# A change to a kernel

A Trainium2 kernel in raw Bass. Each change is traced through the code before it is run; then its result is given, and at the end why.

## The inputs

The reference program's inputs, by name, type and shape:

~~~text
x: float32 [8, 512, 256]
ctx_512: float32 [8, 1024, 128]
L0_attn_conv_w: float32 [256, 1, 3, 3]
L0_attn_pe_w: float32 [256, 256]
L0_attn_qkv_w: float32 [768, 256]
L0_attn_out_w: float32 [256, 256]
L0_xattn_Wk: float32 [256, 256]
L0_xattn_bk: float32 [256]
L0_xattn_Wq: float32 [256, 256]
L0_xattn_bq: float32 [256]
L0_xattn_Wv: float32 [256, 256]
L0_xattn_bv: float32 [256]
L0_xattn_Wck: float32 [128, 256]
L0_xattn_bck: float32 [256]
L0_xattn_Wcq: float32 [256, 256]
L0_xattn_bcq: float32 [256]
L0_xattn_Wcv: float32 [128, 256]
L0_xattn_bcv: float32 [256]
L0_xattn_Wp: float32 [256, 256]
L0_xattn_bp: float32 [256]
L0_ffn_signatures_raw: float32 [64, 256]
L0_ffn_knot_values: float32 [8]
L0_ffn_temperature: float32 [1]
L0_ffn_compress_w1: float32 [256, 64]
L0_ffn_compress_b1: float32 [64]
L0_ffn_compress_w2: float32 [64, 2]
L0_ffn_compress_b2: float32 [2]
L0_ffn_spline_w1: float32 [64, 2, 16]
L0_ffn_spline_b1: float32 [64, 16]
L0_ffn_spline_w2: float32 [64, 16, 1]
L0_ffn_spline_b2: float32 [64, 1]
L0_ffn_directions: float32 [64, 256]
L0_ffn_norm_gamma: float32 [256]
L0_ffn_norm_beta: float32 [256]
L0_ffn_output_scale: float32 [1]
~~~

## The kernel

This version passes the check below. Parts that the changes do not touch are left out, as marked.

~~~python
import concourse.bass as bass
from concourse import mybir
from collections import namedtuple
from contextlib import ExitStack
class Steps:
    def __init__(self, sem, per_batch, b):
        self.sem, self.per_batch, self.b, self.n = sem, per_batch, b, 0
    def mark(self, instruction):
        instruction.then_inc(self.sem, 1)
        self.n += 1
    def wait(self, engine):
        engine.wait_ge(self.sem, self.b * self.per_batch + self.n)
    def end(self):
        assert self.n == self.per_batch, (self.n, self.per_batch)
def decoder_layer(nc, x, xT, ctxT, conv_w, peT, qkT, vT, outT, Wk, bk, Wq, bq, Wv, bv, Wck, bck, Wcq, bcq,
# ... lines 16 to 22 left out
    B, S, D = x.shape
    CC, SC = ctxT.shape[1:]
    H, HD, P = 16, 16, 128
    KD = D // P
    NT = S // P
    NC = SC // P
    RH = S // H
    TILES = signatures.shape[0]
    CL, TPC = 8, TILES // 8
    NK = knots.shape[0]
    HID = cw1.shape[1]
    G = sw1.shape[2]
    SCALE = 1.0 / HD ** 0.5
    GW, GH = 32, 4
# ... lines 37 to 39 left out
    ST = CL + TILES
# ... lines 41 to 44 left out
    TABLE = T_B2 + 1
    PARAMS = TABLE - D
    SELF, CROSS = 0, 1
    STEPS = NT + NC
# ... lines 49 to 51 left out
    ALL_STEPS = HG * STEPS
    RING, EXP_RING = 4, 4
    BURST = 4
# ... lines 55 to 78 stand in the diff
    FFN_STEPS = 70
    SIG_STEPS = 24
    ctx = ExitStack()
    with ctx:
        def sb(name, shape, dt=fp32):
            return ctx.enter_context(nc.sbuf_tensor(name, shape, dt))
        def sem(name):
            return ctx.enter_context(nc.semaphore(name))
        conv_sb = sb("conv_sb", [P, KD, 3])
        pe_sb = sb("pe_sb", [P, KD, D])
        qk_sb, v_sb = sb("qk_sb", [P, KD, 2 * D]), sb("v_sb", [P, KD, D])
        out_sb = sb("out_sb", [P, KD, D])
# ... lines 91 to 105 left out
        cw1_sb, cb1_col = sb("cw1_sb", [P, KD, HID]), sb("cb1_col", [HID, 1])
        cw2_sb, cb2_row = sb("cw2_sb", [HID, 2]), sb("cb2_row", [P, 2])
        table = sb("table", [TILES, TABLE])
        ident, identb = sb("ident", [P, P]), sb("identb", [P, P], bf16)
# ... lines 110 to 114 left out
        comp = sb("comp", [P, NT, 2])[:]
# ... lines 116 to 120 left out
        x_res = sb("x_res", [P, NT, D])
        r_sb = sb("r_sb", [P, NT, D])
        y_sb = sb("y_sb", [P, NT, D])
        v_nat = sb("v_nat", [P, NT, D], bf16)
        qk_nat = sb("qk_nat", [P, NT, 2, CHUNKS, GW], bf16)
        o1T = sb("o1T", [P, KD, S], bf16)
        v1 = sb("v1", [P, H, 4, GW], bf16)
        q_1, k_1 = sb("q_1", [P, HG, S], bf16), sb("k_1", [P, HG, S], bf16)
        xs = sb("xs", [P, KD, S])
        q_s, k_s, q_c = sb("q_s", [P, HG, S]), sb("k_s", [P, HG, S]), sb("q_c", [P, HG, S])
        k_c = sb("k_c", [P, HG, SC])
        v_flat = sb("v_flat", [P, STEPS * H * (HD + 1) + GW - HD - 1])
        v_all = v_flat[:, 0:STEPS * H * (HD + 1)].rearrange("p (t h j) -> p t h j", t=STEPS, h=H)
# ... lines 134 to 141 stand in the diff
        masked = sb("masked", [P, GH, S], bf16)
        stats, mv = sb("stats", [P, 4, NT, 6]), sb("mv", [P, 4, NT, 2])
        ln_var, ln_r = sb("ln_var", [P, 4, NT]), sb("ln_r", [P, 4, NT])
        s1 = work[:, 0:2048].bitcast(bf16).rearrange("p (a t n) -> p a t n", a=2, t=NT)
        e1 = work[:, 2048:2048 + 1024 * E1_SLOTS].bitcast(bf16).rearrange("p (a t n) -> p a t n", a=E1_SLOTS, t=NT)
        p1T = work[:, 2048 + 1024 * E1_SLOTS:2048 + 2048 * E1_SLOTS].bitcast(bf16).rearrange("p (a t j n) -> p a t j n", a=E1_SLOTS, t=NT, j=4)
# ... lines 148 to 174 left out
        hT = sig_work[:].rearrange("p a d -> p (a d)")
        expertT = work[0:TILES, (PT_SLOTS - 1) * GH * S:(PT_SLOTS - 1) * GH * S + S]
        bank = ctx.enter_context(nc.psum_tensor("bank", [P, 8, 512], fp32))
        def bankb(i, n=1):
            return bank[:, i:i + n, :].rearrange("p a n -> p (a n)").bitcast(bf16)
        waited = {e: sem(f"waited_{n}") for n, e in (("pe", nc.tensor), ("dve", nc.vector), ("pool", nc.gpsimd), ("sp", nc.sync))}
        w_first, w_in, pad_ready = (sem(n) for n in ("w_first", "w_in", "pad_ready"))
        x_in, xn_in, ctx_in = sem("x_in"), sem("xn_in"), sem("ctx_in")
        const_ready, init_step = sem("const_ready"), sem("init_step")
        sig_tr, sig_ready = sem("sig_tr"), sem("sig_ready")
        dve_step, ffn_step = sem("dve_step"), sem("ffn_step")
        conv_step, conv_done = sem("conv_step"), sem("conv_done")
# ... lines 187 to 193 stand in the diff
        ex_mm, ex_evac, qk_cast, v_cast = (sem(n) for n in ("ex_mm", "ex_evac", "qk_cast", "v_cast"))
        x_tr, x_evac, y_tr, y_evac = (sem(n) for n in ("x_tr", "x_evac", "y_tr", "y_evac"))
        out_mm, res_done, wp_mm = sem("out_mm"), sem("res_done"), sem("wp_mm")
        ln_stats, ln_var_in, ln_rstd, ln_done = ([sem(f"{n}{k}") for k in range(4)] for n in ("ln_stats", "ln_var", "ln_rstd", "ln_done"))
        pj_mm, pj_evac = sem("pj_mm"), sem("pj_evac")
        ck_mm, ck_evac = sem("ck_mm"), sem("ck_evac")
        vj_mm, vj_evac = sem("vj_mm"), sem("vj_evac")
        slot_in, slot_out = sem("slot_in"), sem("slot_out")
# ... lines 202 to 208 stand in the diff
        out_dma = sem("out_dma")
        def own_wait(engine):
            engine.sem_inc(waited[engine], 1)
# ... lines 212 to 214 left out
        weights = [(wck_sb[:], Wck), (bck_col[:], bck), (out_sb[:], wide(outT)), (wq_sb[:], wide(Wq)), (wk_sb[:], wide(Wk)), (wv_sb[:], wide(Wv)),
# ... lines 216 to 231 left out
        PAIRS, CTX_PAIRS = (NT + NC) // 2, NC // 2
# ... lines 233 to 280 left out
        def last_exp(at):
            return max(n for n in range(FIRST_LATE, ALL_SCORES) if LATE_EXP_BANKS[(n - FIRST_LATE) % len(LATE_EXP_BANKS)] == at)
        def transposed(b, h):
            per_batch = len(range(h % E1_SLOTS, BY_DMA, E1_SLOTS))
            return (b * per_batch + h // E1_SLOTS + 1) * 16
        block = ctx.enter_context(nc.Block())
        @block.sync
        def _(sp):
            sp.sem_inc(out_dma, FIRST)
            def load_x(b):
                sp.wait_ge(conv_done, FIRST + b * KD)
# ... lines 292 to 300 stand in the diff
                    own_wait(nc.sync)
                sp.dma_start(p1T[:, h % E1_SLOTS].rearrange("p t j n -> p (t j) n"),
                             e1[:, h % E1_SLOTS].rearrange("p t n -> p (t n)"), transpose=True).then_inc(p1T_in[h % E1_SLOTS], 16)
            def load_context(b):
                sp.wait_ge(vj_mm, FIRST + b * PAIRS)
                own_wait(nc.sync)
                sp.wait_ge(ck_mm, FIRST + b * CTX_UNITS)
                own_wait(nc.sync)
                sp.dma_start(ctx_sb[:], ctxT[b]).then_inc(ctx_in, 16)
            def load_residual(b, prev):
                if prev:
                    sp.wait_ge(ln_done[1], b * NT)
# ... lines 313 to 428 left out
        def _(act):
            def y_features(j, dst, c):
                act.wait_ge(y_tr, c * 2 + j + 1)
                nc.scalar.copy(dst[:].rearrange("p k n -> p (k n)"), bank[:, 5:7, :].rearrange("p a n -> p (a n)")).then_inc(y_evac, 1)
            def gate_exps(c):
                act.wait_ge(route_mm, c + 1)
                nc.scalar.activation(gates.rearrange("p (t n) -> p t n", t=NT), bank[:, 7, 0:NT * ST].rearrange("p (t n) -> p t n", t=NT)[:, :, 0:CL],
                                     ACT.Exp, scale=temp[:, 2:3]).then_inc(gate_exp, 1)
            def local_exps(c):
                act.wait_ge(sel_ready, c + 1)
# ... lines 439 to 445 stand in the diff
            def first_qk(b, i):
                e = QK_AT[i]
                act.wait_ge(ex_mm, b * EXTRAS + e + 1)
                nc.scalar.copy(qk_nat[:, i, :, :, 0:HD], bank[:, EXTRA_BANKS[e], :].rearrange("p (a c j) -> p a c j", a=2, j=HD)).then_inc(qk_cast, 1)
            def first_v(b):
                for i in range(2):
                    act.wait_ge(ex_mm, b * EXTRAS + V_AT + i + 1)
                    nc.scalar.copy(v_nat[:, 2 * i:2 * i + 2, :].rearrange("p a n -> p (a n)"),
                                   bank[:, EXTRA_BANKS[V_AT + i], :]).then_inc(v_cast, 1)
            def batch(b, prev=True, ahead=True):
                uses, base, c = all_uses[prev], uses_before(b, prev), b - 1
                def exp1(h):
                    if h >= E1_SLOTS:
# ... lines 459 to 471 stand in the diff
                    n = b * (H - BY_DMA) + h - BY_DMA
                    act.wait_ge(tile_tr, n * NT + NT)
                    nc.scalar.copy(p1T[:, h % E1_SLOTS, 2:4].rearrange("p t j n -> p (t j n)"), bankb(1)).then_inc(tile_act, 1)
                def out1(k):
                    act.wait_ge(o1_mm, b * H + 8 * (k + 1))
                    nc.scalar.copy(o1T[:, k, :], bank[:, PV1_BANKS[k], :]).then_inc(o1_copied, 1)
                def features():
                    for k in range(KD):
                        act.wait_ge(x_tr, b * KD + k + 1)
                        nc.scalar.copy(featB[:, k, :], bank[:, k, :]).then_inc(x_evac, 1)
                def context_key(e):
                    u, i = e // 2, 2 * (e // 4) + e % 2
                    half = u % 2
# ... lines 485 to 492 stand in the diff
                            i = 2 * n + half
                            nc.scalar.activation(unit_dst[kind][:, i, :], bank[:, UNIT_BANKS[u], :], ACT.Identity,
                                                 bias=unit_bias[kind][:, i:i + 1], scale=live_col[:, half:half + 1]).then_inc(pj_evac, 1)
                def probabilities(s):
# ... lines 497 to 499 left out
                    for g in range(GH):
                        n = GH * s + g
                        act.wait_ge(sT_mm, b * ALL_SCORES + n + 1)
                        nc.scalar.activation(pT[:, s % PT_SLOTS, g, q0:S], exp_bank(n)[:, 0:S - q0], ACT.Exp,
                                             scale=SCALE).then_inc(pT_ready, 1)
                for h in range(H):
# ... lines 506 to 510 left out
                    if prev:
                        if h == 0:
# ... lines 513 to 542 stand in the diff
                y_features(0, featA, c)
# ... lines 544 to 556 stand in the diff
            batch(0, prev=False)
            for b in range(1, B - 2):
                batch(b)
            batch(B - 2)
            batch(B - 1, ahead=False)
            tail(B - 1)
        @block.vector
        def _(dve):
            dve.sem_inc(conv_done, FIRST)
            def convolve(b):
                dve.wait_ge(x_in, b * 16 * KD + 16 * KD)
                for k in range(KD):
                    nc.vector.tensor_scalar(xs[:, k, :], xT_pad[:, k, 0:S], conv_sb[:, k, 0:1], None, ALU.mult).then_inc(conv_step, 1)
                    dve.wait_ge(conv_step, (b * KD + k) * 2 + 1)
                    nc.vector.scalar_tensor_tensor(xs[:, k, :], xT_pad[:, k, 1:S + 1], conv_sb[:, k, 1:2],
                                                   xs[:, k, :], ALU.mult, ALU.add).then_inc(conv_step, 1)
                    dve.wait_ge(conv_step, (b * KD + k) * 2 + 2)
                    nc.vector.scalar_tensor_tensor(xs[:, k, :], xT_pad[:, k, 2:S + 2], conv_sb[:, k, 2:3],
                                                   xs[:, k, :], ALU.mult, ALU.add).then_inc(conv_done, 1)
            def add_position(b):
                dve.wait_ge(ex_mm, b * EXTRAS + KD)
                for k in range(KD):
                    nc.vector.tensor_tensor(xs[:, k, :], bank[:, EXTRA_BANKS[k], :], xs[:, k, :], ALU.add).then_inc(ex_evac, 1)
            def first_qk(b, *tiles):
                for i in tiles:
                    dve.wait_ge(qk_cast, b * NT + i + 1)
                    for a, dst in enumerate((q_1, k_1)):
                        nc.vector.transpose(dst[:, i, :], qk_nat[:, i, a].rearrange("p c j -> p (c j)")).then_inc(qk_ready, 1)
            def scores1(b, h):
                u = b * H + h
                for t in range(NT):
                    dve.wait_ge(s1_mm, u * NT + t + 1)
                    if h >= 2:
                        dve.wait_ge(e1_ready, (u - 2) * NT + t + 1)
                    nc.vector.tensor_scalar(s1[:, h % 2, t, :], bank[:, (NT * h + t) % A1_BANKS, :], -SCALE, None, ALU.mult, ALU.min,
                                            accum_out=neg1[:, h % 2, t:t + 1]).then_inc(s1_evac, 1)
# ... lines 593 to 678 left out
            def expert_columns(base, uses):
                use = uses["expert",]
                dve.wait_ge(slot_in, base + use + 1)
# ... lines 682 to 688 stand in the diff
                    sf.mark(ins)
                    sf.wait(dve)
                def column(i):
                    return comp[:, :, i:i + 1].broadcast_to([P, NT, G])
                dve.wait_ge(comp_done, c + 1)
                dve.wait_ge(gather_in, c + 1)
                param = bank[:, GATHER_BANKS[0], 0:NT * PARAMS].rearrange("p (t n) -> p t n", t=NT)
                w1, b1, w2, b2 = (a - D for a in (T_W1, T_B1, T_W2, T_B2))
                do(nc.vector.tensor_tensor(hh, param[:, :, w1:w1 + G], column(0), ALU.mult))
                do(nc.vector.tensor_tensor(hh2, param[:, :, w1 + G:b1], column(1), ALU.mult))
                do(nc.vector.tensor_tensor(hh, hh, hh2, ALU.add))
# ... lines 700 to 722 left out
            def third_norm(c):
                ln_apply(2, c, lambda t: nc.vector.scalar_tensor_tensor(
                    r_sb[:, t, :], z_sb[:, t, :], ln_r[:, 2, t:t + 1], r_sb[:, t, :], ALU.mult, ALU.add))
# ... lines 726 to 729 left out
            def batch(b, prev=True, ahead=2):
# ... lines 731 to 733 left out
                def do(ins):
                    st.mark(ins)
# ... lines 736 to 755 stand in the diff
                def transposed_half(h):
                    n = b * (H - BY_DMA) + h - BY_DMA
                    dve.wait_ge(tile_tr, n * NT + 2)
                    nc.vector.tensor_copy(p1T[:, h % E1_SLOTS, 0:2].rearrange("p t j n -> p (t j n)"), bankb(0)).then_inc(tile_dve, 1)
                for h in range(H):
                    sum1(h)
# ... lines 762 to 768 stand in the diff
                    if h + 2 < H:
                        scores1(b, h + 2)
                    if prev:
                        if h == 0:
                            second_residual(c, sf)
                        if h == 1:
                            dve.wait_ge(out_dma, FIRST + (b - 1) * 16)
# ... lines 776 to 783 stand in the diff
                    cluster_gates(c, sf, 1)
                dve.wait_ge(o1_copied, b * KD + KD)
                nc.vector.tensor_copy(featA[:, 1, :].rearrange("p (r c) -> p r c", c=CHUNKS),
                                      o1T[:, 1, :].rearrange("p (c r) -> p r c", c=CHUNKS)).then_inc(tok_ready, 1)
# ... lines 788 to 790 left out
                if ahead:
                    first_qk(b + 1, 0)
                dve.wait_ge(xn_in, b * 16 + 16)
                for i in range(2):
                    dve.wait_ge(out_mm, b * 2 + i + 1)
# ... lines 796 to 839 left out
                def finish(kind, i):
# ... lines 841 to 844 left out
                    nc.vector.reciprocal(rec[:, kind], o[:, :, :, HD]).then_inc(rec_step, 1)
                    dve.wait_ge(rec_step, b * 2 * HG + n + 1)
                    nc.vector.tensor_tensor(y if kind == SELF else y_tmp[:], o[:, :, :, 0:HD],
                                            rec[:, kind].unsqueeze(3).broadcast_to([P, NT, GH, HD]), ALU.mult).then_inc(slot_out, 1)
                    if kind == CROSS:
                        dve.wait_ge(slot_out, base + use + 1)
                        nc.vector.tensor_tensor(y, y, y_tmp[:], ALU.add).then_inc(y_done, 1)
                for m in range(LEAD):
                    if m == NT + 2:
                        put_rows(SELF, 0)
                    maxima(m)
                    if prev and m == EXPERT_LEAD:
# ... lines 857 to 862 stand in the diff
                        spline(c, sf)
                for s in range(ALL_STEPS):
# ... lines 865 to 868 left out
                    if s == LATE_STEP + 3 and ahead == 2:
# ... lines 870 to 891 left out
            def tail(c):
# ... lines 893 to 910 left out
                last_norm(c)
                sf.end()
            dve.wait_ge(w_first, W_FIRST)
            dve.wait_ge(pad_ready, 3)
            convolve(0)
            add_position(0)
            first_qk(0, 0, 1, 2, 3)
            dve.wait_ge(w_in, W_IN)
            dve.wait_ge(const_ready, 1)
            q0, q1 = sig_work[:, 0, :], sig_work[:, 1, :]
            setup = [0]
# ... lines 922 to 959 left out
        def _(pe):
            for primed in (vj_mm, ck_mm):
                pe.sem_inc(primed, FIRST)
            mm = nc.tensor.matmul
            def project(dst, lhsT, rhs, tiles=KD):
                for k in range(tiles):
                    last = mm(dst, lhsT(k), rhs(k), start=(k == 0), stop=(k == tiles - 1))
                return last
            def free_slot(b, base, uses, use):
# ... lines 969 to 973 left out
                elif use >= RING:
                    pe.wait_ge(slot_out, base + use - RING + 1)
                return slot(uses, use)
            def position(b, m):
                pe.wait_ge(conv_done, FIRST + b * KD + KD)
# ... lines 979 to 990 stand in the diff
                        last = project(bank[:, EXTRA_BANKS[V_AT + i], D * half:D * (half + 1)], lambda k: xs[:, k, P * t:P * (t + 1)],
                                       lambda k: v_sb[:, k, :])
                    last.then_inc(ex_mm, 1)
            def token_out(w, first_bank, done):
                for t in range(NT):
                    last = project(bank[:, first_bank + t // 2, D * (t % 2):D * (t % 2 + 1)], lambda k: featA[:, k, P * t:P * (t + 1)],
                                   lambda k: w[:, k, :])
                    if t % 2:
                        last.then_inc(done, 1)
            def to_features(src, first_bank, done):
                for t in range(NT):
                    for k in range(KD):
                        last = nc.tensor.transpose(bank[:, first_bank + k, P * t:P * (t + 1)], src[:, t, P * k:P * (k + 1)], ident[:])
# ... lines 1004 to 1013 left out
            def route(c):
                pe.wait_ge(y_evac, c * 2 + 2)
                for t in range(NT):
                    last = project(bank[:, 7, ST * t:ST * (t + 1)], lambda k: featB[:, k, P * t:P * (t + 1)], lambda k: sigT[:, k, :])
                last.then_inc(route_mm, 1)
                project(bank[0:HID, 5, :], lambda k: cw1_sb[:, k, :], lambda k: featB[:, k, :]).then_inc(gelu_in, 1)
            def expert_columns(c, base, uses):
                dst = free_slot(c + 1, base, uses, uses["expert",])
                pe.wait_ge(expert_ready, (c + 1) * NT)
                own_wait(nc.tensor)
                for t in range(NT):
                    last = nc.tensor.transpose(dst[0:TILES, P * t:P * (t + 1)], expert[:, t, :], ident[:])
                last.then_inc(slot_in, 1)
# ... lines 1027 to 1033 stand in the diff
                pe.wait_ge(slot_out, base + uses["expert",] + 1)
                for t in range(NT):
                    mm(bank[:, params, PARAMS * t:PARAMS * (t + 1)], expertT[:, P * t:P * (t + 1)], table[:, D:TABLE], start=True, stop=True)
                for t in range(NT):
                    last = mm(bank[:, dirs[t // 2], D * (t % 2):D * (t % 2 + 1)], expertT[:, P * t:P * (t + 1)], table[:, 0:D], start=True, stop=True)
                last.then_inc(gather_in, 1)
            def first_scores(b, t):
                mm(bank[:, t, :], q_1[0:GW, 0, P * t:P * (t + 1)], k_1[0:GW, 0, :], start=True, stop=True,
                   tile_position=(0, 0)).then_inc(s1_mm, 1)
            def batch(b, prev=True, ahead=True):
# ... lines 1044 to 1051 left out
                def pv1(h):
                    if h < BY_DMA:
                        pe.wait_ge(p1T_in[h % E1_SLOTS], transposed(b, h))
                    else:
                        n = b * (H - BY_DMA) + h - BY_DMA
                        pe.wait_ge(tile_dve, n + 1)
                        pe.wait_ge(tile_act, n + 1)
                    g = h // 2 % 4
                    for j in range(4):
                        last = mm(bank[GW * g:GW * (g + 1), PV1_BANKS[h // 8], :], v1[:, h, j, :], p1T[:, h % E1_SLOTS, :, j, :],
# ... lines 1062 to 1068 stand in the diff
                        pe.wait_ge(tile_dve, n)
                        pe.wait_ge(tile_act, n)
                    for t in range(NT):
                        pe.wait_ge(p1_dve, b * DVE_PER_BATCH + per_tile + t + 1)
                        own_wait(nc.tensor)
                        for j in range(4):
                            last = nc.tensor.transpose(bankb(t // 2)[:, 4 * P * (t % 2) + P * j:4 * P * (t % 2) + P * (j + 1)],
                                                       e1[:, h % E1_SLOTS, t, P * j:P * (j + 1)], identb[:])
                        last.then_inc(tile_tr, 1)
                def keep_clock(at, n):
                    for _ in range(n):
                        mm(bank[:, at, :], identb[:], k_1[:, 0, :], start=True, stop=True)
# ... lines 1081 to 1084 left out
                def values(i):
                    if i == 0:
# ... lines 1087 to 1096 stand in the diff
                        else:
                            t = 2 * (i - CTX_PAIRS) + half
                            last = project(dst, lambda k: featB[:, k, P * t:P * (t + 1)], lambda k: wv_sb[:, k, :])
                    last.then_inc(vj_mm, 1)
                def context_key(u):
                    n, half = u // 2, u % 2
# ... lines 1103 to 1109 stand in the diff
                if prev:
                    heads_to_features(c)
                for h in range(2, H):
                    scores1(h)
                    if h >= 5:
                        pv1(h - 5)
                    if prev:
                        if h == 2:
                            second_out(c)
# ... lines 1119 to 1146 stand in the diff
                        last = mm(bank[:, UNIT_BANKS[u], :], w[:, k, P * n:P * (n + 1)], featB[:, k, :], start=(k == 0), stop=(k == KD - 1))
                    last.then_inc(pj_mm, 1)
                if ahead:
                    pe.wait_ge(o1_copied, b * KD + 1)
                    position(b + 1, 0)
                pv1(H - 5)
                pv1(H - 4)
                transpose_tiles(H - 2)
                if ahead:
                    pe.wait_ge(vj_evac, b * PAIRS + CTX_PAIRS)
                    position(b + 1, 1)
                pv1(H - 3)
                transpose_tiles(H - 1)
                pe.wait_ge(ck_evac, (b + 1) * 2 * CTX_UNITS)
                pe.wait_ge(vj_evac, b * PAIRS + CTX_PAIRS)
                pv1(H - 2)
                pv1(H - 1)
                if ahead:
                    first_qk(b + 1, 0)
                pe.wait_ge(tok_ready, (b + 1) * KD)
                token_out(out_sb, 0, out_mm)
                if ahead:
                    first_v(b + 1)
                    first_qk(b + 1, 1)
                for i in range(NT):
                    pe.wait_ge(ln_done[0], b * NT + i + 1)
                    for k in range(KD):
                        last = nc.tensor.transpose(bank[:, k, P * i:P * (i + 1)], x_res[:, i, P * k:P * (k + 1)], ident[:])
                        if i == NT - 1:
                            last.then_inc(x_tr, 1)
# ... lines 1177 to 1184 stand in the diff
                        pe.wait_ge(pj_evac, b * 2 * UNITS + (4 * (i // 2) + 2 + i % 2 + 1 if kind == SELF else 2 * HG + i + 1))
                    g = (r + 2) % GH
                    dst, rows = free_slot(b, base, uses, uses["max", m, r]), slice(GW * g, GW * (g + 1))
                    if kind == SELF:
                        n = P * (u + 1)
                        mm(dst[:, 0:n], q_s[rows, i, P * u:n], k_s[rows, i, 0:n], start=True, stop=True,
                           tile_position=(GW * g, 0)).then_inc(slot_in, 1)
                    else:
                        t, half = u // 2, u % 2
                        mm(dst, q_c[rows, i, P * t:P * (t + 1)], k_c[rows, i, S * half:S * (half + 1)], start=True, stop=True,
# ... lines 1195 to 1229 left out
                def pv(j, steps=range(BURST)):
# ... lines 1231 to 1235 left out
                    for s in range(first, last_step + 1):
                        kind, i, u = part_of(s)
                        q0, tile = (P * u, u) if kind == SELF else (0, NT + u)
                        for g in range(GH):
                            at = tile * H * (HD + 1) + (GH * i + g) * (HD + 1)
                            last = mm(dst[GW * g:GW * (g + 1), q0:S], v_flat[:, at:at + GW], pT[:, s % PT_SLOTS, g, q0:S],
                                      start=(s % BURST == 0), stop=(s % BURST == BURST - 1), tile_position=(0, GW * g))
                    if last_step % BURST == BURST - 1:
                        last.then_inc(slot_in, 1)
                FIRST_HALF, SECOND_HALF = range(BURST // 2), range(BURST // 2, BURST)
                def o_transpose(kind, i):
                    pe.wait_ge(slot_out, base + uses["pv", bursts_of(kind, i)[-1]] + 1)
                    dst = free_slot(b, base, uses, uses["o", kind, i])
                    for t in range(NT):
# ... lines 1250 to 1278 stand in the diff
                        for r in range(n * g, n * (g + 1)):
                            scores(first + r // GH, r % GH)
# ... lines 1281 to 1303 left out
            def tail(c):
# ... lines 1305 to 1310 left out
                compressed(c)
                expert_columns(c, base, tail_uses)
                gather(c, base, tail_uses)
# ... lines 1314 to 1323 stand in the diff
            for k in range(KD):
                last = nc.tensor.transpose(bank[:, 0, TILES * k:TILES * (k + 1)], sig_work[:, 0, P * k:P * (k + 1)],
                                           ident[0:TILES, 0:TILES])
            last.then_inc(sig_tr, 1)
# ... lines 1328 to 1357 left out
        bias = arrays[n].reshape(2, 2, 4, 16).transpose(2, 1, 3, 0)
# ... lines 1359 to 1364 left out
~~~

## The check

Each version is built for the chip and then run in the instruction-level simulator with its race detector on. The run must end, and the outputs must be finite and agree with the reference within bounds. A version can fail by a data race, a semaphore race, a deadlock, NaN or inf, wrong values, a read of memory that it has not written, or a refusal by the build. The simulator fills memory that was never written with NaN and refuses most reads of bytes that still belong to an earlier tile.

## Change 1, to the kernel above

~~~diff
--- before.py
+++ after.py
@@ -55,24 +55,26 @@
     BURSTS = STEPS // BURST
     CHUNKS = 16
     EXTRAS = KD + NT + 2
-    EXTRA_BANKS = (4, 7, 2, 5, 7, 3, 6, 7)
-    QK_AT, V_AT = (2, 5, 6, 7), 3
-    DVE_TILES = 3
+    EXTRA_BANKS = (7, 7, 7, 6, 2, 5, 7, 3)
+    QK_AT, V_AT = (2, 3, 4, 7), 5
     A1_BANKS, E1_SLOTS = 4, 5
     FILLERS = 8
     BY_DMA = H - 2
-    DVE_PER_BATCH, ACT_PER_BATCH = BY_DMA * DVE_TILES + (H - BY_DMA) * NT, BY_DMA * (NT - DVE_TILES)
+    ACT_NORMS = [h < BY_DMA and h not in (9, 11, 13) for h in range(H)]
+    DVE_TILES = [NT - a for a in ACT_NORMS]
+    DVE_PER_BATCH, ACT_PER_BATCH = sum(DVE_TILES), sum(ACT_NORMS)
     PV1_BANKS = (4, 6)
     FFN_USES = 1
     USES = ALL_SCORES + (4 + BURSTS) * HG + FFN_USES
     EXPERT_LEAD, GATHER_LEAD, SPLINE_LEAD = 1, 2, 3
-    GATHER_BANKS, VALUES_LEAD = (4, 5, 6), (1, 3)
+    GATHER_BANKS, COMP_AT = (4, 5, 6), NT * PARAMS
+    VALUES_LEAD, VALUES_BANKS = (1, 5), (7, 6)
     HALVES_FROM = 9
     LATE_STEP = 37
     LATE_BANKS, LATE_EXP_BANKS = (6, 7), (4, 5, 0, 1, 2, 3)
     LATE_RING = len(LATE_BANKS)
     UNITS, CTX_UNITS = 3 * HG // 2, HG
-    UNIT_BANKS = (4, 5, 4, 5, 6, 7)
+    UNIT_BANKS = (4, 5, 6, 7, 4, 5)
     PT_SLOTS = 6
     FIRST = 1
     DVE_STEPS = 5
@@ -134,8 +136,8 @@
         o_rows = featA
         work = sb("work", [P, PT_SLOTS * GH * S])
         y_tmp = sb("y_tmp", [P, NT, GH, HD])
-        neg1, denb1 = sb("neg1", [P, 2, NT], bf16), sb("denb1", [P, 2, NT], bf16)
-        den1, rden1 = sb("den1", [P, 2, NT]), sb("rden1", [P, 2, NT])
+        neg1, den1 = sb("neg1", [P, 2, NT], bf16), sb("den1", [P, 2, NT], bf16)
+        rden1 = sb("rden1", [P, 2, NT])
         top_s, top_c = sb("top_s", [P, 2, NT, P]), sb("top_c", [P, 2, NT, P])
         top_half = sb("top_half", [P, 2, GH, NT, 2])
         rec = sb("rec", [P, 2, NT, GH])
@@ -187,7 +189,7 @@
         v1_ready = sem("v1_ready")
         s1_mm, s1_evac, e1_ready = sem("s1_mm"), sem("s1_evac"), sem("e1_ready")
         qk_ready = sem("qk_ready")
-        den_step, rden_ready, p1_dve, p1_act = (sem(n) for n in ("den_step", "rden_ready", "p1_dve", "p1_act"))
+        rden_ready, p1_dve, p1_act = (sem(n) for n in ("rden_ready", "p1_dve", "p1_act"))
         p1T_in = [sem(f"p1T_in{i}") for i in range(E1_SLOTS)]
         tile_tr, tile_dve, tile_act = sem("tile_tr"), sem("tile_dve"), sem("tile_act")
         o1_mm, o1_copied, tok_ready = sem("o1_mm"), sem("o1_copied"), sem("tok_ready")
@@ -202,7 +204,7 @@
         cross_top = sem("cross_top")
         sT_mm, pT_ready, causal_done = sem("sT_mm"), sem("pT_ready"), sem("causal_done")
         rec_step, y_done = sem("rec_step"), sem("y_done")
-        route_mm, gelu_in, gelu_done = sem("route_mm"), sem("gelu_in"), sem("gelu_done")
+        route_mm, gelu_in, hidden_in, gelu_done = sem("route_mm"), sem("gelu_in"), sem("hidden_in"), sem("gelu_done")
         comp_mm, comp_b, comp_done, gate_exp, sel_ready = sem("comp_mm"), sem("comp_b"), sem("comp_done"), sem("gate_exp"), sem("sel_ready")
         expert_ready, tiles_in = sem("expert_ready"), sem("tiles_in")
         gather_in, param_read, spline_done = sem("gather_in"), sem("param_read"), sem("spline_done")
@@ -292,9 +294,9 @@
                 for k in range(KD):
                     sp.dma_start(xT_pad[:, k, 1:S + 1], xT[b, k * P:(k + 1) * P, :]).then_inc(x_in, 16)
             def transpose1(b, h):
-                sp.wait_ge(p1_dve, b * DVE_PER_BATCH + (h + 1) * DVE_TILES)
+                sp.wait_ge(p1_dve, b * DVE_PER_BATCH + sum(DVE_TILES[:h + 1]))
                 own_wait(nc.sync)
-                sp.wait_ge(p1_act, b * ACT_PER_BATCH + (h + 1) * (NT - DVE_TILES))
+                sp.wait_ge(p1_act, b * ACT_PER_BATCH + sum(ACT_NORMS[:h + 1]))
                 own_wait(nc.sync)
                 if h >= E1_SLOTS:
                     sp.wait_ge(o1_mm, b * H + h - E1_SLOTS + 1)
@@ -439,7 +441,10 @@
                 nc.scalar.activation(gates, gates, ACT.Exp, scale=temp[:, 2:3]).then_inc(gate_exp, 1)
             def hidden(c):
                 act.wait_ge(gelu_in, c + 1)
-                nc.scalar.activation(hT, bank[0:HID, 5, :], ACT.Gelu, bias=cb1_col[:, 0:1], scale=1.0).then_inc(gelu_done, 1)
+                nc.scalar.copy(hT, bank[0:HID, 5, :]).then_inc(hidden_in, 1)
+            def gelu(c):
+                act.wait_ge(hidden_in, c + 1)
+                nc.scalar.activation(hT, hT, ACT.Gelu, bias=cb1_col[:, 0:1], scale=1.0).then_inc(gelu_done, 1)
             def compress(c):
                 act.wait_ge(comp_b, c + 1)
                 nc.scalar.activation(comp, comp, ACT.Tanh).then_inc(comp_done, 1)
@@ -459,13 +464,14 @@
                         act.wait_ge(p1T_in[h % E1_SLOTS], transposed(b, h - E1_SLOTS))
                     for t in range(NT):
                         act.wait_ge(s1_evac, (b * H + h) * NT + t + 1)
-                        nc.scalar.activation(e1[:, h % E1_SLOTS, t, :], s1[:, h % 2, t, :], ACT.Exp, bias=neg1[:, h % 2, t:t + 1],
-                                             scale=-1.0, accum_out=den1[:, h % 2, t:t + 1]).then_inc(e1_ready, 1)
+                        with nc.allow_low_precision(reason="the sum is rounded to bf16 as in the reference"):
+                            nc.scalar.activation(e1[:, h % E1_SLOTS, t, :], s1[:, h % 2, t, :], ACT.Exp, bias=neg1[:, h % 2, t:t + 1],
+                                                 scale=-1.0, accum_out=den1[:, h % 2, t:t + 1]).then_inc(e1_ready, 1)
                 def norm1(h):
                     if h >= BY_DMA:
                         return
                     act.wait_ge(rden_ready, b * H + h + 1)
-                    for t in range(DVE_TILES, NT):
+                    for t in range(DVE_TILES[h], NT):
                         e = e1[:, h % E1_SLOTS, t, :]
                         nc.scalar.activation(e, e, ACT.Copy, scale=rden1[:, h % 2, t:t + 1]).then_inc(p1_act, 1)
                 def transposed_half(h):
@@ -485,8 +491,8 @@
                     act.wait_ge(ck_mm, FIRST + b * CTX_UNITS + u + 1)
                     nc.scalar.activation(k_c[:, i, S * half:S * (half + 1)], bank[:, 5, :], ACT.Identity,
                                          bias=bck_col[:, i:i + 1], scale=live_col[:, i % 2:i % 2 + 1]).then_inc(ck_evac, 1)
-                def units(first, end):
-                    for u in range(first, end):
+                def units(*which):
+                    for u in which:
                         kind, n = unit_of[u]
                         act.wait_ge(pj_mm, b * UNITS + u + 1)
                         for half in range(2):
@@ -513,30 +519,33 @@
                             y_features(0, featA, c)
                         if h == 4:
                             y_features(1, featB, c)
-                        if h == 5:
+                        if h == 6:
                             gate_exps(c)
-                        if h == 6:
                             hidden(c)
-                        if h == 9:
-                            compress(c)
+                    if ahead and h == 5:
+                        first_qk(b + 1, 0)
+                    if ahead and h == 7:
+                        first_qk(b + 1, 1)
                     if 0 <= h - 8 < 2 * CTX_UNITS:
                         context_key(h - 8)
                 for h in range(BY_DMA, H):
                     transposed_half(h)
                 out1(1)
                 if ahead:
-                    first_qk(b + 1, 0)
+                    first_qk(b + 1, 2)
                 if prev:
                     local_exps(c)
                 if ahead:
                     first_v(b + 1)
-                    first_qk(b + 1, 1)
+                    first_qk(b + 1, 3)
                 features()
-                units(0, 2)
-                if ahead:
-                    first_qk(b + 1, 2)
-                    first_qk(b + 1, 3)
-                units(2, UNITS)
+                units(0, 1, 2)
+                if prev:
+                    gelu(c)
+                units(3)
+                if prev:
+                    compress(c)
+                units(4, 5)
                 for s in range(ALL_STEPS):
                     probabilities(s)
             def tail(c):
@@ -544,13 +553,14 @@
                 y_features(1, featB, c)
                 gate_exps(c)
                 hidden(c)
+                gelu(c)
                 compress(c)
                 local_exps(c)
             act.wait_ge(pad_ready, 3)
-            first_qk(0, 0)
+            for i in range(NT - 1):
+                first_qk(0, i)
             first_v(0)
-            for i in range(1, NT):
-                first_qk(0, i)
+            first_qk(0, NT - 1)
             act.wait_ge(w_in, W_IN)
             act.wait_ge(const_ready, 1)
             act.wait_ge(sig_ready, SIG_STEPS)
@@ -573,10 +583,9 @@
                     dve.wait_ge(conv_step, (b * KD + k) * 2 + 2)
                     nc.vector.scalar_tensor_tensor(xs[:, k, :], xT_pad[:, k, 2:S + 2], conv_sb[:, k, 2:3],
                                                    xs[:, k, :], ALU.mult, ALU.add).then_inc(conv_done, 1)
-            def add_position(b):
-                dve.wait_ge(ex_mm, b * EXTRAS + KD)
-                for k in range(KD):
-                    nc.vector.tensor_tensor(xs[:, k, :], bank[:, EXTRA_BANKS[k], :], xs[:, k, :], ALU.add).then_inc(ex_evac, 1)
+            def add_position(b, k):
+                dve.wait_ge(ex_mm, b * EXTRAS + k + 1)
+                nc.vector.tensor_tensor(xs[:, k, :], bank[:, EXTRA_BANKS[k], :], xs[:, k, :], ALU.add).then_inc(ex_evac, 1)
             def first_qk(b, *tiles):
                 for i in tiles:
                     dve.wait_ge(qk_cast, b * NT + i + 1)
@@ -682,7 +691,7 @@
                 nc.vector.tensor_copy(expertT, slot(uses, use)[0:TILES, :]).then_inc(slot_out, 1)
             def compressed(c):
                 dve.wait_ge(comp_mm, c + 1)
-                nc.vector.tensor_tensor(comp, bank[:, 5, 0:2 * NT].rearrange("p (t i) -> p t i", t=NT),
+                nc.vector.tensor_tensor(comp, bank[:, GATHER_BANKS[0], COMP_AT:COMP_AT + 2 * NT].rearrange("p (t i) -> p t i", t=NT),
                                         cb2_row[:].unsqueeze(1).broadcast_to([P, NT, 2]), ALU.add).then_inc(comp_b, 1)
             def spline(c, sf):
                 def do(ins):
@@ -736,20 +745,19 @@
                     st.wait(dve)
                 def sum1(h):
                     dve.wait_ge(e1_ready, (b * H + h + 1) * NT)
-                    nc.vector.tensor_copy(denb1[:, h % 2, :], den1[:, h % 2, :]).then_inc(den_step, 1)
-                    dve.wait_ge(den_step, b * H + h + 1)
                     if h >= 2:
-                        dve.wait_ge(p1_act, b * ACT_PER_BATCH + (h - 1) * (NT - DVE_TILES))
-                    nc.vector.reciprocal(rden1[:, h % 2, :], denb1[:, h % 2, :]).then_inc(rden_ready, 1)
+                        dve.wait_ge(p1_act, b * ACT_PER_BATCH + sum(ACT_NORMS[:h - 1]))
+                    nc.vector.reciprocal(rden1[:, h % 2, :], den1[:, h % 2, :]).then_inc(rden_ready, 1)
                 def norm1(h):
                     dve.wait_ge(rden_ready, b * H + h + 1)
-                    for t in range(DVE_TILES if h < BY_DMA else NT):
+                    for t in range(DVE_TILES[h]):
                         e = e1[:, h % E1_SLOTS, t, :]
                         nc.vector.tensor_scalar(e, e, rden1[:, h % 2, t:t + 1], None, ALU.mult).then_inc(p1_dve, 1)
                 def values(i):
                     dve.wait_ge(vj_mm, FIRST + b * PAIRS + i + 1)
                     row, t = (bcv_row, NT + 2 * i) if i < CTX_PAIRS else (bv_row, 2 * (i - CTX_PAIRS))
-                    nc.vector.tensor_tensor(v_all[:, t:t + 2, :, 0:HD], bank[:, 7, :].rearrange("p (t h j) -> p t h j", t=2, h=H),
+                    at = 7 if i < CTX_PAIRS else VALUES_BANKS[i - CTX_PAIRS]
+                    nc.vector.tensor_tensor(v_all[:, t:t + 2, :, 0:HD], bank[:, at, :].rearrange("p (t h j) -> p t h j", t=2, h=H),
                                             row[:].rearrange("p (h j) -> p h j", h=H).unsqueeze(1).broadcast_to([P, 2, H, HD]),
                                             ALU.add).then_inc(vj_evac, 1)
                 scores1(b, 1)
@@ -762,8 +770,8 @@
                     norm1(h)
                     if prev and h == BY_DMA:
                         cluster_gates(c, sf, 0)
-                    if ahead and h == H - 1:
-                        add_position(b + 1)
+                    if ahead and h in (2, 3):
+                        add_position(b + 1, h - 2)
                     if h >= BY_DMA:
                         transposed_half(h)
                     if h + 2 < H:
@@ -776,8 +784,6 @@
                             second_norm(c)
                         if h == 6:
                             router_scores(c)
-                        if h == 7:
-                            compressed(c)
                     if h in (7, 9, 11, 13):
                         values((h - 7) // 2)
                 if prev:
@@ -857,6 +863,8 @@
                         expert_columns(base, uses)
                     if ahead and m in (0, 1):
                         first_qk(b + 1, 2 + m)
+                    if prev and m == SPLINE_LEAD:
+                        compressed(c)
                     if m in VALUES_LEAD:
                         values(CTX_PAIRS + VALUES_LEAD.index(m))
                     if prev and m == SPLINE_LEAD:
@@ -913,7 +921,8 @@
             dve.wait_ge(w_first, W_FIRST)
             dve.wait_ge(pad_ready, 3)
             convolve(0)
-            add_position(0)
+            for k in range(KD):
+                add_position(0, k)
             first_qk(0, 0, 1, 2, 3)
             dve.wait_ge(w_in, W_IN)
             dve.wait_ge(const_ready, 1)
@@ -976,15 +985,16 @@
                 return slot(uses, use)
             def position(b, m):
                 pe.wait_ge(conv_done, FIRST + b * KD + KD)
+                if m > 0:
+                    pe.wait_ge(ex_evac, b * KD + m)
                 project(bank[:, EXTRA_BANKS[m], :], lambda k: pe_sb[:, k, P * m:P * (m + 1)],
                         lambda k: xs[:, k, :]).then_inc(ex_mm, 1)
             def first_qk(b, i):
-                if i < 2:
+                if i == 0:
                     pe.wait_ge(ex_evac, (b + 1) * KD)
-                if i == 3:
-                    pe.wait_ge(v_cast, (b + 1) * 2)
                 project(bank[:, EXTRA_BANKS[QK_AT[i]], :], lambda k: xs[:, k, P * i:P * (i + 1)], lambda k: qk_sb[:, k, :]).then_inc(ex_mm, 1)
             def first_v(b):
+                pe.wait_ge(qk_cast, b * NT + 1)
                 for i in range(2):
                     for half in range(2):
                         t = 2 * i + half
@@ -1027,7 +1037,7 @@
             def compressed(c):
                 pe.wait_ge(gelu_done, c + 1)
                 for t in range(NT):
-                    last = mm(bank[:, 5, 2 * t:2 * t + 2], hT[:, P * t:P * (t + 1)], cw2_sb[:], start=True, stop=True)
+                    last = mm(bank[:, GATHER_BANKS[0], COMP_AT + 2 * t:COMP_AT + 2 * t + 2], hT[:, P * t:P * (t + 1)], cw2_sb[:], start=True, stop=True)
                 last.then_inc(comp_mm, 1)
             def gather(c, base, uses):
                 params, *dirs = GATHER_BANKS
@@ -1062,7 +1072,7 @@
                                   start=(h % 2 == 0 and j == 0), stop=(h % 2 == 1 and j == 3), tile_position=(0, GW * g))
                     last.then_inc(o1_mm, 1)
                 def transpose_tiles(h):
-                    n, per_tile = b * (H - BY_DMA) + h - BY_DMA, BY_DMA * DVE_TILES + (h - BY_DMA) * NT
+                    n, per_tile = b * (H - BY_DMA) + h - BY_DMA, sum(DVE_TILES[:h])
                     if h == BY_DMA:
                         pe.wait_ge(s1_evac, (b + 1) * H * NT)
                     else:
@@ -1087,10 +1097,16 @@
                         pe.wait_ge(ctx_in, b * 16 + 16)
                         if prev:
                             pe.wait_ge(tiles_in, b)
+                        if ahead:
+                            pe.wait_ge(qk_cast, (b + 1) * NT + 1)
                     else:
                         pe.wait_ge(vj_evac, b * PAIRS + i)
+                    if i == CTX_PAIRS + 1:
+                        pe.wait_ge(pj_evac, b * 2 * UNITS + 6)
+                        if prev:
+                            pe.wait_ge(spline_done, b)
                     for half in range(2):
-                        dst = bank[:, 7, D * half:D * (half + 1)]
+                        dst = bank[:, 7 if i < CTX_PAIRS else VALUES_BANKS[i - CTX_PAIRS], D * half:D * (half + 1)]
                         if i < CTX_PAIRS:
                             t = 2 * i + half
                             last = mm(dst, ctx_sb[:, P * t:P * (t + 1)], wcv_sb[:], start=True, stop=True)
@@ -1103,7 +1119,7 @@
                     if u > 0:
                         pe.wait_ge(ck_evac, b * 2 * CTX_UNITS + 2 * u)
                     elif prev:
-                        pe.wait_ge(comp_b, b)
+                        pe.wait_ge(hidden_in, b)
                     mm(bank[:, 5, :], wck_sb[:, P * n:P * (n + 1)], ctx_sb[:, S * half:S * (half + 1)],
                        start=True, stop=True).then_inc(ck_mm, 1)
                 scores1(1)
@@ -1119,28 +1135,61 @@
                         if h == 5:
                             tokens_to_features(c)
                         if h == 6:
+                            if ahead:
+                                pe.wait_ge(qk_cast, (b + 1) * NT + 1)
                             route(c)
-                        if h == 8:
-                            compressed(c)
+                    if ahead and h in (3, 4):
+                        position(b + 1, h - 3)
+                    if ahead and h == 5:
+                        first_qk(b + 1, 0)
+                    if ahead and h == 7:
+                        if prev:
+                            pe.wait_ge(y_evac, b * 2)
+                        first_qk(b + 1, 1)
                     if h in (8, 10, 12, 14):
                         values((h - 8) // 2)
                     if h in (9, 11, 13, 15):
                         context_key((h - 9) // 2)
-                    if h < 13:
-                        keep_clock(7 if h < 6 else 6, FILLERS if h < 8 else FILLERS // 2)
+                    if ahead and h == 9:
+                        pe.wait_ge(qk_cast, (b + 1) * NT + 2)
+                    if 9 <= h < 13:
+                        keep_clock(6, 4 if h % 2 else 2)
+                pv1(H - 5)
+                pv1(H - 4)
+                transpose_tiles(H - 2)
+                pv1(H - 3)
+                transpose_tiles(H - 1)
+                pe.wait_ge(ck_evac, (b + 1) * 2 * CTX_UNITS)
+                pe.wait_ge(vj_evac, b * PAIRS + CTX_PAIRS)
+                pv1(H - 2)
+                pv1(H - 1)
+                if ahead:
+                    first_qk(b + 1, 2)
+                pe.wait_ge(tok_ready, (b + 1) * KD)
+                token_out(out_sb, 0, out_mm)
+                if ahead:
+                    first_v(b + 1)
+                    first_qk(b + 1, 3)
+                for i in range(NT):
+                    pe.wait_ge(ln_done[0], b * NT + i + 1)
+                    for k in range(KD):
+                        last = nc.tensor.transpose(bank[:, k, P * i:P * (i + 1)], x_res[:, i, P * k:P * (k + 1)], ident[:])
+                        if i == NT - 1:
+                            last.then_inc(x_tr, 1)
+                pe.wait_ge(o1_copied, (b + 1) * KD)
                 def unit(u):
                     kind, n = unit_of[u]
                     w = unit_w[kind]
                     if u == 1 and ahead:
                         pe.wait_ge(v_cast, (b + 2) * 2)
-                    if u in (2, 3):
-                        pe.wait_ge(pj_evac, b * 2 * UNITS + 2 * (u - 1))
-                    if prev and u == 2:
+                    if u == 3:
+                        pe.wait_ge(vj_evac, b * PAIRS + CTX_PAIRS + 1)
+                    if u in (4, 5):
+                        pe.wait_ge(pj_evac, b * 2 * UNITS + 2 * (u - 3))
+                    if prev and u == 4:
                         pe.wait_ge(param_read, b)
-                    if prev and u in (3, 4):
+                    if prev and u == 5:
                         pe.wait_ge(spline_done, b)
-                    if u == 5:
-                        pe.wait_ge(vj_evac, (b + 1) * PAIRS)
                     for k in range(KD):
                         if u == 0:
                             pe.wait_ge(x_evac, b * KD + k + 1)
@@ -1177,8 +1226,6 @@
                 pe.wait_ge(o1_copied, (b + 1) * KD)
                 unit(0)
                 unit(1)
-                if ahead:
-                    first_qk(b + 1, 2)
                 def scores(m, r):
                     kind, i, u = part_of(m)
                     if r == 0 and u == 0:
@@ -1250,29 +1297,27 @@
                         last = nc.tensor.transpose(dst[:, P * t:P * (t + 1)], o_rows[:, kind, P * t:P * (t + 1)], ident[:])
                     last.then_inc(slot_in, 1)
                 if ahead:
-                    pe.wait_ge(qk_cast, (b + 1) * NT + 2)
+                    pe.wait_ge(qk_cast, (b + 2) * NT)
                 for m in range(LEAD):
                     if m == NT + 2:
                         max_rows(SELF, 0)
                     for r in range(GH):
                         scores(m, r)
-                    if ahead and m == 0:
-                        first_qk(b + 1, 3)
+                    if m == 0:
+                        unit(2)
                     if prev and m == EXPERT_LEAD:
                         expert_columns(c, base, uses)
                     if prev and m == GATHER_LEAD:
-                        pe.wait_ge(pj_evac, b * 2 * UNITS + 4)
-                        if ahead:
-                            pe.wait_ge(qk_cast, (b + 1) * NT + 3)
+                        pe.wait_ge(pj_evac, b * 2 * UNITS + 6)
                         gather(c, base, uses)
+                    if prev and m == SPLINE_LEAD:
+                        compressed(c)
+                    if m in (3, 4):
+                        unit(m)
+                    if m == 5:
+                        unit(5)
                     if m in VALUES_LEAD:
-                        if ahead:
-                            pe.wait_ge(qk_cast, (b + 2) * NT)
                         values(CTX_PAIRS + VALUES_LEAD.index(m))
-                    if m >= 4:
-                        unit(2 * m - 6 if m < 6 else 5)
-                    if m == 4:
-                        unit(3)
                 for s in range(ALL_STEPS):
                     first, n = maxima_before(s), maxima_before(s + 1) - maxima_before(s)
                     for g in range(GH):
@@ -1314,10 +1359,10 @@
             pe.wait_ge(w_first, W_FIRST)
             for m in range(KD):
                 position(0, m)
-            first_qk(0, 0)
+            for i in range(NT - 1):
+                first_qk(0, i)
             first_v(0)
-            for i in range(1, NT):
-                first_qk(0, i)
+            first_qk(0, NT - 1)
             pe.wait_ge(const_ready, 1)
             pe.wait_ge(w_in, W_IN)
             pe.wait_ge(sig_ready, 5)
~~~

### Trace

1. The diff, hunk by hunk.
 - Constants: `EXTRA_BANKS`, `QK_AT`, `V_AT`, per-head `ACT_NORMS`/`DVE_TILES`, `COMP_AT`, `VALUES_BANKS`, `UNIT_BANKS` (banks 2 to 7).
 - `denb1` goes; `den1` is bf16; `den_step` goes, `hidden_in` comes.
 - SP `transpose1`: waits on `p1_dve` and `p1_act` by prefix sums.
 - ACT: `hidden` is split into a copy and `gelu`; `norm1` is per head; `first_qk`, units, `gelu` and `compress` are reordered.
 - DVE: `add_position(b, k)` moves to h = 2, 3; `compressed` reads the parameter bank; `values` uses banks 7 and 6.
 - PE `position`, `first_qk`, `first_v`, `compressed`, `values`, `context_key`: new banks and waits.
 - PE `batch`, @@ -1119: `position` and `first_qk` enter the head loop; a block from `pv1(H - 5)` to the `x_tr` transposes is added before `def unit`; the unit waits change.
 - @@ -1177: `first_qk(b + 1, 2)` removed. @@ -1250: units and values rescheduled. @@ -1314: prologue order.

2. Constants and prefix sums. `H = 16`, so `BY_DMA = 14`. `ACT_NORMS` is true for h in 0..13 except 9, 11, 13, giving 11 ACT tiles. `DVE_TILES` is 3 for those heads, 4 elsewhere: 11·3 + 5·4 = 53 for DVE. Heads 14 and 15 give 4, and ACT's `norm1` returns early there. SP for h = 9 waits for `p1_dve` 9·3 + 4 = 31 and `p1_act` 9. Both match what DVE and ACT add up to head 9. This closes.

3. `den1` in bf16. ACT writes `accum_out=den1[...]` under `allow_low_precision`, and DVE takes the reciprocal straight from it after `e1_ready`. The deleted copy only rounded to bf16. The Trainium skill's ScalarE page gives fp32 internal compute, so the rounding falls on the output. `rden1` stays guarded by `sum(ACT_NORMS[:h - 1])`. Closed.

4. Extras in the head loop, batch 0, ahead. At h = 3 `position(1, 0)` writes bank 7. DVE at h = 2 waits for `ex_mm` 8 + 1 = 9 and adds. Could this lock up? PE's `scores1(3)` reuses the four score banks, which DVE emptied of head 2 at its h = 0, before its wait, so PE reaches the position. `position(1, 1)` waits for `ex_evac` 2 + 1 = 3, which that add supplies. `first_qk(1, 0)` at h = 5 writes bank 7 after `ex_evac` 4. `first_qk(1, 1)` at h = 7 writes bank 6; the fillers on bank 6 begin at h = 9 after `qk_cast` 4 + 2 = 6. No cycle appears here.

5. The added block before `def unit`. In batch 0 PE now runs, straight after the head loop, `pv1(11)`, `pv1(12)`, `transpose_tiles(14)`, `pv1(13)`, `transpose_tiles(15)`, the `ck_evac`/`vj_evac` waits, `pv1(14)`, `pv1(15)`, `first_qk(1, 2)`, `token_out`, `first_v(1)`, `first_qk(1, 3)`, the `x_res` transposes with `x_tr`, and `pe.wait_ge(o1_copied, (b + 1) * KD)`. Was the old copy of this block removed? The hunk covers old lines 1119 to 1146 and ends inside `unit` at the `x_evac` wait. The next hunk starts at old line 1177 with the `o1_copied` wait. Old lines 1147 to 1176 lie between them, and the kernel prints them: the `mm` and `pj_mm` of `unit`, then `if ahead: pe.wait_ge(o1_copied, b * KD + 1); position(b + 1, 0)`, `pv1(H - 5)`, and so on to `last.then_inc(x_tr, 1)`. The offsets agree: the first hunk ends at old 1147 and new 1196, a shift of 49, and 1177 becomes 1226, also 49. Nothing was deleted between. The block therefore runs twice in every batch, at batch level rather than inside `unit`.

6. Second copy, first instruction group, batch 0. `pe.wait_ge(o1_copied, 1)` is already met. `position(1, 0)` waits for `conv_done` FIRST + 2 + 2, met earlier for the first position, and has no `ex_evac` wait because m = 0. It writes bank `EXTRA_BANKS[0]` = 7. Who last used bank 7? `first_v(1)` in the first copy wrote pair i = 1 to `EXTRA_BANKS[6]` = 7. ACT reads that bank in `first_v`: `act.wait_ge(ex_mm, ...)`, then the copy with `.then_inc(v_cast, 1)`.
 Is a wait on `v_cast` met before the new write? The only printed PE wait is `if u == 1 and ahead: pe.wait_ge(v_cast, (b + 2) * 2)` inside `unit(1)`, which is called after the second copy. The `o1_copied` wait for 2 is met by ACT's `out1(1)`, which precedes `first_v` in ACT's program. The `ln_done[0]` waits come from the first norm, whose lines are left out, so an indirect order through it cannot be judged from the print. No visible wait orders this pair.

7. Second copy, the transposes, which do not depend on that unseen norm. After `x_tr` the first copy leaves normed features in banks 0 and 1. ACT's `features()` waits for `x_tr` k + 1 and reads `bank[:, k, :]`, signalling `x_evac`. PE goes on to `pv1(11)`, `pv1(12)` and `transpose_tiles(14)`. Its waits are `s1_evac` 64 and `p1_dve` up to the prefix sum plus 4, all long met; the `pv1` waits on `p1T_in` are met too. It then writes `bankb(0)` and `bankb(1)`, that is banks 0 and 1. Is an `x_evac` wait in between? The only printed wait on `x_evac` is in `unit(0)`, which comes after the second copy.
 The ACT read happens after `x_tr`, and PE's new write also happens after `x_tr` with nothing ordering the two. The `ln_done` waits precede `x_tr`, so they cannot order a read that follows it. This is a data race on PSUM. The PSUM page of the Trainium skill warns that a TensorE write and a ScalarE read of one bank and quadrant at the same time raise a collision and return wrong data.

8. Does something stop PE before that write? `tile_dve` and `tile_act` are not waited on for h = 14. The second `position(1, 1)` comes after this `transpose_tiles(14)`, and its waits (`vj_evac`, `ex_evac` 3) are already met. There is no hang on the way. A semaphore counted twice does follow: `ex_mm`, `o1_mm`, `tile_tr`, `out_mm` and `x_tr` all rise beyond their per-batch totals. `x_tr` reaches 4 in batch 0, so batch 1's ACT wait for 3 is met too early. That is later than the bank race.

9. Remaining places. `values` in bank 6 waits for `pj_evac` 6, which covers unit 2 in bank 6, and for `spline_done` where prev. Unit 3 on bank 7 waits for `vj_evac` CTX_PAIRS + 1, supplied by the values of m = 1. `gelu` waits on its own copy through `hidden_in`, so the in-place read of `hT` is ordered. DVE's `compressed` at m = 3 follows PE's `compressed`, and `spline` needs `comp_done`, which ACT reaches after unit 3, itself issued by PE at m = 3. No cycle there. Whether `COMP_AT + 8` fits in 512 columns depends on left-out constants and is not judged.

10. Weighing. The retained second copy of the tail block is certain in every batch. A fault free of unseen lines is the `transpose_tiles(14)` write into banks 0 and 1 against ACT's `features()` read; the bank 7 write against `first_v` is probably flagged before it. Both are unordered accesses to the same PSUM. The overcounted semaphores and wrong values would come only afterwards. The forecast is a failure by data race in batch 0.

Verdict before the run: it fails with a data race (chance of passing: 3 in 100).

### Result

The version failed with a data race.

~~~text
PsumBankConflict: PSUM bank conflict (core 0): PE WRITE(bank) and the earlier Activation READ(bank) both use PSUM bank 7, partitions 0-31, and nothing orders them: the earlier instruction is Activation instruction #98 and engine PE is only synchronized with Activation instructions through #95.
Prior Instruction I-1912 : ACT TensorCopy wait:S[ex_mm]>=15 out=[dt.bfloat16@v_nat_set+512:[[1024, 128], [1, 512]]] in=[dt.float32@bank_set+3584:[[4096, 128], [1, 512]]]  update:S[v_cast]++1
Current Instruction I-16107 :  PE Matmult wait:S[conv_done]>=5 out=[dt.float32@bank_set+3584:[[4096, 128], [1, 512]]] in=[dt.float32@xs_set:[[1024, 128], [1, 512]], dt.float32@pe_sb_set:[[512, 128], [1, 128]]] start_tensor_calc=True stop_tensor_calc=False tile_size=(128, 128) tile_position=(0, 0) 
~~~

## Trying a fix

Step 6 found it: the duplicate `position(b + 1, 0)` is instruction I-16107, with `conv_done` 5, writing bank 7. I-1912, ACT's copy in `first_v`, waits for `ex_mm` 15 and reads that bank. The old block must go, because the added one already holds the new order.

~~~diff
--- before.py
+++ after.py
@@ -1196,33 +1196,4 @@
                         last = mm(bank[:, UNIT_BANKS[u], :], w[:, k, P * n:P * (n + 1)], featB[:, k, :], start=(k == 0), stop=(k == KD - 1))
                     last.then_inc(pj_mm, 1)
-                if ahead:
-                    pe.wait_ge(o1_copied, b * KD + 1)
-                    position(b + 1, 0)
-                pv1(H - 5)
-                pv1(H - 4)
-                transpose_tiles(H - 2)
-                if ahead:
-                    pe.wait_ge(vj_evac, b * PAIRS + CTX_PAIRS)
-                    position(b + 1, 1)
-                pv1(H - 3)
-                transpose_tiles(H - 1)
-                pe.wait_ge(ck_evac, (b + 1) * 2 * CTX_UNITS)
-                pe.wait_ge(vj_evac, b * PAIRS + CTX_PAIRS)
-                pv1(H - 2)
-                pv1(H - 1)
-                if ahead:
-                    first_qk(b + 1, 0)
-                pe.wait_ge(tok_ready, (b + 1) * KD)
-                token_out(out_sb, 0, out_mm)
-                if ahead:
-                    first_v(b + 1)
-                    first_qk(b + 1, 1)
-                for i in range(NT):
-                    pe.wait_ge(ln_done[0], b * NT + i + 1)
-                    for k in range(KD):
-                        last = nc.tensor.transpose(bank[:, k, P * i:P * (i + 1)], x_res[:, i, P * k:P * (k + 1)], ident[:])
-                        if i == NT - 1:
-                            last.then_inc(x_tr, 1)
-                pe.wait_ge(o1_copied, (b + 1) * KD)
                 unit(0)
                 unit(1)
~~~

With the old block gone, PE issues each position, head product, transpose and projection once per batch. `ex_mm` rises by 8, `x_tr` by KD, and bank 7 is next written after a `qk_cast` or `v_cast` wait. The `o1_copied` wait survives in the added block. The risk is a second fault in the rescheduled banks: left-out slot waits guard banks 6 and 7 for the late scores, and `COMP_AT` may not fit. The printed waits pair up, so a pass is likely. Chance of passing: 82 in 100.

The patched version gave wrong values.

~~~text
output 0 (8, 512, 256): relative error 1.237e+00 (under 2e-2 is asked for); farthest at (1, 247, 215): 3.194013833999634 for -3.578275203704834
~~~

### A second try, on top of the first

The first fault is gone, and another that it hid now shows: no race is reported, but output 0 has relative error 1.237. `position(b, m)` multiplies both halves of `xs`, because `project` sums over every k. The old `add_position` waited for `ex_mm` b * EXTRAS + KD, so both products were taken before either add. The new one adds half 0 after count b * EXTRAS + 1, and `position(b, 1)` waits for that add through `ex_evac` b * KD + 1. It then reads a half 0 that already holds its position term. The repair must keep both halves old until count KD while bank 7 is emptied between the products. `q_c[:, 0, :]` can hold the first product: its old values are dead then, and the units refill it. A bank outside 7 would rest on left-out users.

~~~diff
--- before.py
+++ after.py
@@ -191,4 +191,5 @@
         qk_ready = sem("qk_ready")
         rden_ready, p1_dve, p1_act = (sem(n) for n in ("rden_ready", "p1_dve", "p1_act"))
+        pos_step = sem("pos_step")
         p1T_in = [sem(f"p1T_in{i}") for i in range(E1_SLOTS)]
         tile_tr, tile_dve, tile_act = sem("tile_tr"), sem("tile_dve"), sem("tile_act")
@@ -586,4 +587,10 @@
             def add_position(b, k):
                 dve.wait_ge(ex_mm, b * EXTRAS + k + 1)
+                if k == 0:
+                    nc.vector.tensor_copy(q_c[:, 0, :], bank[:, EXTRA_BANKS[0], :]).then_inc(ex_evac, 1)
+                    return
+                dve.wait_ge(ex_evac, b * KD + 1)
+                nc.vector.tensor_tensor(xs[:, 0, :], q_c[:, 0, :], xs[:, 0, :], ALU.add).then_inc(pos_step, 1)
+                dve.wait_ge(pos_step, b + 1)
                 nc.vector.tensor_tensor(xs[:, k, :], bank[:, EXTRA_BANKS[k], :], xs[:, k, :], ALU.add).then_inc(ex_evac, 1)
             def first_qk(b, *tiles):
~~~

Both products now read the unadded `xs`, and `ex_evac` still rises by KD = 2 per batch, so every PE wait keeps its meaning. `pos_step` rises once per batch and orders the two adds. The new risk is `q_c`: the previous batch's PE reads end before DVE's last slots, and ACT refills it after `tok_ready`, but a left-out user or setup write could conflict. A further value fault may also remain. A pass is more likely than not. Chance of passing: 78 in 100.

The patched version passed the check.

The run bears out both causes; the patched version was not run on a chip. The patch cures both faults: one tail remains, and both products read the unadded `xs`. It gives up nothing of PE's new order and adds a copy and DVE's waits on `ex_evac` and `pos_step`; none of these was tested alone. That `q_c[:, 0, :]` is dead there and refilled by the units was partly a guess, since `unit_dst` and other users of `q_c` are left out.

## Why change 1 failed

Two rules decide the case. The first comes from the message and the PSUM page of the Trainium skill: a TensorE write and a ScalarE read of one bank and quadrant must be ordered. Before the change the single tail issued both `position` calls ahead of `first_v(b + 1)`, and the first of them used bank 4. If the two accesses overlapped on a chip, the page gives `PSUM_COLLISION` and wrong data; this was not run.

The second rule comes from the code: an update in place must wait until every product of the old value has been taken. Before the change `EXTRA_BANKS` gave the two position products banks 4 and 7, and `add_position` waited for both. With one bank, `ex_evac` has to mean that the bank was emptied while `xs` still holds its old value. The race detector is silent on this, because the waits order every access, though in an order that gives other values.

The trace in hindsight. Step 5 decided the first fault by finding the undeleted tail, and step 6 named the exact pair the message reports. The message settles step 6's doubt, which rested on the left-out norm lines: `ln_done[0]` gave PE no order past ACT #95.

Step 4 missed the second fault. It noted that the add supplies the count `position(1, 1)` waits for, and checked this for a lock-up only; it did not ask which `xs` the second product then reads. The forecast of a data race held all the same, since the race ended the run before any values were compared.

Step 5 has one false count: "ends at old 1147 and new 1196". The hunk's last lines are old 1146 and new 1195; the shift of 49 stands. Step 1's "(banks 2 to 7)" holds only for the bank lists taken together; `UNIT_BANKS` alone uses banks 4 to 7.

Step 7's second race, `transpose_tiles(14)` against `features()` on banks 0 and 1, follows from the code but no run reached it. The patched version lacks it: with one tail, `unit(0)` waits for `x_evac` first. The same holds for step 8's `x_tr` of 4 in batch 0. Step 9 left `COMP_AT` unjudged because its constants are left out; the patched version keeps it and passes.

To carry over. When a change moves a block of PE work, check from the hunk ranges that the old copy is really deleted, then check that each PSUM bank that a surviving copy rewrites is ordered after its last reader, by a direct wait or through other waits. Where a change splits an update in place, check also that each product still reads the old value: a wait can order two accesses the wrong way round.
